# A change to a kernel

A Trainium2 kernel in raw Bass. Each change is traced through the code before it is run; then its result is given, and at the end why.

## The inputs

From the reference program:

~~~python
kernel_name = 'mk_macaron_d2_jaxref_r8_782ae7'
~~~

The reference program's inputs, by name, type and shape:

~~~text
L0_attn_hidden_states: float32 [1, 1024, 256]
L0_attn_Wq: float32 [256, 256]
L0_attn_Wk: float32 [256, 256]
L0_attn_Wv: float32 [256, 256]
L0_attn_Wo: float32 [256, 256]
L0_attn_learnable_bias: float32 [32, 128]
L0_attn_softmax_offset: float32 [32]
L0_ffn_gate_cp: float32 [2033]
L0_ffn_up_cp: float32 [2033]
L0_ffn_down_cp: float32 [2033]
L1_attn_w_q: float32 [256, 2048]
L1_attn_w_kv: float32 [256, 1024]
L1_attn_w_dense: float32 [2048, 256]
L1_ffn_w_gate_up: float32 [2048, 256]
L1_ffn_w_proj: float32 [256, 1024]
~~~

## The kernel

This version passes the check below. Parts that the changes do not touch are left out, as marked.

~~~python
import struct
from contextlib import ExitStack
import numpy as np
import concourse.bass as bass
from concourse import mybir
F32 = mybir.dt.float32
F32R = mybir.dt.float32r
BF16 = mybir.dt.bfloat16
F16 = mybir.dt.float16
U8 = mybir.dt.uint8
U32 = mybir.dt.uint32
ALU = mybir.AluOpType
ACT = mybir.ActivationFunctionType
AX_X = mybir.AxisListType.X
P = 128
S = 1024
D = 256
TB = S // P
KT = D // P
HALF = 512
INTER = 1024
MT = INTER // P
# ... lines 23 to 34 left out
STRIP_ROWS = 32
SEQ = 3 * BAND
STRIP = SEQ - STRIP_ROWS
H1 = 16
GR = 4
DH = 128
SCALE1 = DH ** -0.5
# ... lines 42 to 58 left out
def shape_constants():
# ... lines 60 to 78 left out
    btab = np.concatenate([hi, hi, lo], axis=1).transpose(1, 0, 2).reshape(ROWS, 2 * P).copy()
# ... lines 80 to 84 left out
    fr = np.outer(np.arange(S, dtype=np.float32), inv).astype(np.float32)
    c, s = np.cos(fr.astype(np.float64)), np.sin(fr.astype(np.float64))
    rope = np.repeat(np.stack([c.T, s.T]), H0, axis=1).transpose(1, 0, 2).reshape(P, 2 * S).astype(np.float32)
    ident = np.eye(P, dtype=np.float32)
# ... lines 89 to 91 left out
    return {"c_gtab": gtab, "c_btab": btab, "c_mask_in": mask_in, "c_mask_dn": mask_dn,
            "c_rope": rope, "c_ident": ident, "c_causal": causal, "c_flip": flip}
# ... lines 94 to 98 left out
def element_bytes(dt):
    return {F32: 4, F32R: 4, BF16: 2, F16: 2, U32: 4}[dt]
def build(nc, a):
    ctx = ExitStack()
    with ctx:
        def sem(name):
            return ctx.enter_context(nc.semaphore(name))
        class Zone:
            def __init__(self, at):
                self.at = at
            def __call__(self, name, shape, dt):
# ... lines 110 to 112 left out
                t = nc.alloc_sbuf_tensor_at(name, shape, dt, offset=self.at)
                self.at += -(-n * element_bytes(dt) // 32) * 32
# ... lines 115 to 117 left out
        pair = [ctx.enter_context(nc.psum_tensor(f"pair{i}", [P, 2 * HALF], F32)) for i in range(4)]
        keep = Zone(16512)
        X = keep("X", [P, TB, D], F32)
        xn = keep("xn", [P, TB, D], F32)
        ln_zone = keep.at
        lnH = keep("lnH", [P, KT, S], F32R)
        lnL = keep("lnL", [P, KT, S], F32R)
        ident_t = keep("ident", [P, P], F32)
        ident = ident_t[:, :]
# ... lines 127 to 137 left out
        zone_a = keep.at
        za = Zone(zone_a)
        W0 = za("W0", [P, 3, 2, KT * INTER], F32R)
        zone_z = za.at
        za = Zone(zone_a)
        WQ1 = za("WQ1", [P, 2, KT, H1 * DH], F32R)
        zone_wkv = za.at
        WKV1 = za("WKV1", [P, 2, KT, 2 * GR * DH], F32R)
        assert za.at <= zone_z
# ... lines 147 to 149 left out
        WO1 = z("WO1", [P, 2, H1, D], F32R)
        zone_f = z.at
# ... lines 152 to 158 left out
        sqa_at = z.at
        sqa = z("sqa", [P, S], F32)
        OT = z("OT", [P, KT, S], F32)
        zone_q = z.at
        w_raw = z("w_raw", [P, 2, 2048], F32)
        assert z.at <= 229344, z.at
# ... lines 165 to 170 left out
        assert z.at <= zone_f
# ... lines 172 to 176 left out
        assert z.at <= 229344
# ... lines 178 to 182 left out
        assert z.at <= 229344
        seq_dram = nc.dram_tensor("seq_dram", (3, NSEQ, SEQ), BF16, kind="Internal").ap()
        z = Zone(zone_z)
        MT3 = z("MT3", [3 * GH, 2, S], BF16)
        oS = z("oS", [P, S], F32)
        zone_kt = z.at
        KT3 = z("KT3", [P, 3, GH, S], BF16)
        QT0 = z("QT0", [P, GH, S], BF16)
        zone_v = z.at
# ... lines 192 to 194 left out
        assert z.at <= zone_f
        V9 = z("V9", [P, TB, H0, D0], F32)
        stripS = z("stripS", [P, GH, HALF], F32)
        AH, AL = (Zone(zone_kt + 2 * GH * S * i)(f"A{i}", [P, KT, S], F32R) for i in (0, 2))
# ... lines 199 to 205 left out
        zone_pt = z.at
        PT = z("PT", [P, 4, GH, HALF], F32)
        zone_w = z.at
# ... lines 209 to 216 left out
        assert z.at <= 229344, z.at
# ... lines 218 to 223 left out
        assert z.at <= 229344, z.at
        z = Zone(ln_zone)
        QT2 = z("QT2", [P, 2, GH, S], BF16)
        assert z.at <= ln_zone + 16384
        wa_raw = Zone(zone_z)("wa_raw", [P, KT, 4 * D], F32)
        z = Zone(zone_kt + 2 * GH * S)
        WQK = z("WQK", [P, 2, KT, 2, D], F32R)
        WV = z("WV", [P, 2, KT, D], F32R)
        assert z.at <= zone_kt + 6 * GH * S
        rope = Zone(zone_v)("rope", [P, 2, S], F32)
# ... lines 234 to 245 stand in the diff
        den1 = z("den1", [P, 2], F32)
        rec1 = z("rec1", [P, 4], F32)
        assert z.at <= 229344, z.at
        ACC1 = xn[:, :, :].rearrange("p t d -> p (t d)").rearrange("p (k s) -> p k s", k=KT)
        causal = Zone(sqa_at)("causal", [P, P], F32)
        s = {}
        for name in ("cst_in ident_in cst pool_cst off_in sp_mask_dn sp_gc sp_gp sp_gh sp_g2 sp_gl sp_gt sp_bt sp_mask sp_a sp_b sp_pred sp_hi sp_lo ln_stats ln_aggr "
# ... lines 253 to 259 stand in the diff
        xh_in = [sem(f"xh_in{i}") for i in range(2)]
        strip_s = [sem(f"strip_s{i}") for i in range(GH)]
        qk_in = [sem(f"qk_in{i}") for i in range(3)]
        qk_out = [sem(f"qk_out{i}") for i in range(2)]
        qk_first = sem("qk_first")
# ... lines 265 to 270 stand in the diff
        NORM_AFTER = [1, 3, 4, None]
        AT_SUMS, AT_BACK, AT_ADD, AT_STATS, AT_APPLY, AT_TURN = MT + 3, MT + 4, MT + 4, MT + 5, MT + 6, MT + 7
        OUT_BANKS = [5, 0, 2, 3]
        QUANT_AT = {5: (0, 1), 6: (2,), 7: (3,), 8: (4,), 9: (5,)}
        def a_turn(half):
            return 8 + 4 * half
# ... lines 277 to 282 left out
        PIECES = [(0, slice(0, NCHUNK // 2)), (1, slice(0, NCHUNK // 2)), (0, slice(NCHUNK // 2, NCHUNK)), (1, slice(NCHUNK // 2, NCHUNK)),
                  (2, slice(0, NCHUNK))]
# ... lines 285 to 298 left out
        for ib in range(TB):
            j0 = max(0, (ib + 1) * P - HALF)
            TILES1.append((ib, 0, j0, (ib + 1) * P - j0))
            for c, j in enumerate(range(0, j0, HALF)):
                TILES1.append((ib, c + 1, j, min(HALF, j0 - j)))
# ... lines 304 to 312 left out
        UNITS2 = [(half, jb) for half in range(2) for jb in range(4 * half + 4)]
        NU = len(UNITS2)
        def unit_columns(u):
            half, jb = UNITS2[u]
            i0 = max(HALF * half, P * jb)
# ... lines 318 to 334 left out
        def band_of(u):
            i0, ni = unit_columns(u)
            at = i0 - P * UNITS2[u][1]
            return min(2 * P - at, ni), at
# ... lines 339 to 344 left out
        def pair_of(n):
            return pair[n % 3 if n < 8 else n % 2]
# ... lines 347 to 362 left out
        def wait_ring(eng, use):
            i = at_ring[use] - 3
            if i < 0:
                eng.wait_ge(s["s1_max"], GH * N1)
            else:
                kind, n, h = RING[i]
                if kind == "s":
                    eng.wait_ge(s["s1_max"], n + 1)
                elif kind == "m":
                    eng.wait_ge(s["m_ev"], 2 * n + h + 1)
                else:
                    eng.wait_ge(s["on"], 2 * n + h + 1)
        M_OPS = 6
        UNITS = ((1, 0), (0, 0), (1, 1), (0, 1))
        def unit_pair(u):
            return pair[(2, 3, 0, 1)[u]]
        STEPS = H1 * TB
        RT = []
        ORDER = [7, 0, 6, 1, 5, 2, 4, 3]
        def block_of(n):
            return ORDER[n % TB]
# ... lines 384 to 387 left out
        def kv_part(t, part):
            kind, i = KV[t]
            return KH1[:, part, i // 2, HALF * (i % 2):HALF * (i % 2 + 1)] if kind == "k" else VH1[:, part, i, :]
        def layer1_part(c, part):
            if c < 2:
                return WO1[:, part, 8 * c:8 * (c + 1), :].rearrange("p e n -> p (e n)")
            if c == 2:
                return WKV1[:, part, :, :].rearrange("p k n -> p (k n)")
# ... lines 396 to 409 stand in the diff
        def xn_row(n, i):
            return XN_AT[i] if n == 5 else i
        def dense_at(n):
            if n >= STEPS:
# ... lines 414 to 428 stand in the diff
        def sums_bank(f, tc):
            return bank[4] if (f, tc) == (3, 1) else bank[2 * tc]
        def count_rt(use):
            return sum(1 for u in RT[:at_rt[use] + 1] if u[0] == use[0])
        def rt_bank(use):
            return bank[(4, 5, 3)[at_rt[use] % 3]]
        def wait_rt_bank(eng, use):
            i = at_rt[use] - 3
# ... lines 437 to 443 stand in the diff
            xv = a["hidden"][0].rearrange("(t p) d -> p t d", p=P)
            sp.dma_start(X[:, 0:4, :], xv[:, 0:4, :]).then_inc(xh_in[0], 16)
            sp.dma_start(gtab[:, :], a["c_gtab"]).then_inc(s["sp_gt"], 16)
            sp.dma_start(cprow[:, 0, :], a["cp"][0]).then_inc(w0_in[0], 16)
            sp.dma_start(ident, a["c_ident"]).then_inc(s["ident_in"], 16)
# ... lines 449 to 457 left out
            for rows, src in ((slice(0, H0), bc), (slice(H0, NSEQ), a["band_rows"][0:GH])):
                sp.dma_start(seq[rows, 0:2 * P], src[:, P - 1, :]).then_inc(s["seq_in"], 16)
                sp.dma_start(seq[rows, 2 * P:LSEQ], src[:, 0, P + 1:2 * P]).then_inc(s["seq_in"], 16)
# ... lines 461 to 488 left out
            def load_heads(g, cols, done):
                heads = slice(GH * g, GH * (g + 1))
                to_q = queries(g)
                for r in range(3):
                    src = qk_dram[1, :, :, heads, cols].rearrange("a j h t -> (a j) h t")
                    sp.dma_start(KT3[24 * r:24 * (r + 1), g % 3, :, cols], src).then_inc(done, 16)
                    n = D0 * (3 - r)
                    src = qk_dram[0, r:3, :, heads, cols].rearrange("a j h t -> (a j) h t")
                    sp.dma_start(to_q[24 * r:24 * r + n, :, cols], src).then_inc(done, 16)
                    if r:
                        src = qk_dram[0, 0:r, :, heads, cols].rearrange("a j h t -> (a j) h t")
                        sp.dma_start(to_q[24 * r + n:24 * (r + 1), :, cols], src).then_inc(done, 16)
            def load_group(g):
# ... lines 502 to 507 left out
                load_heads(g, slice(0, S), qk_in[g % 3])
# ... lines 509 to 531 left out
            for half in range(2):
# ... lines 533 to 540 left out
                load_heads(0, slice(HALF * half, HALF * (half + 1)), (qk_first, qk_in[0])[half])
# ... lines 542 to 560 left out
            for c in range(5):
                if c >= 2:
                    sp.wait_ge(s["w1_lo"], c - 1)
                src = [a["w_dense"][0:8 * P, :].rearrange("(e p) n -> p e n", p=P), a["w_dense"][8 * P:16 * P, :].rearrange("(e p) n -> p e n", p=P),
                       a["w_kv"].rearrange("(k p) n -> p k n", p=P), a["w_q"][0:P, :], a["w_q"][P:2 * P, :]][c]
                dst = w_raw[:, c % 2, :]
                if c == 2:
                    dst = dst.rearrange("p (k n) -> p k n", k=2)
# ... lines 569 to 574 stand in the diff
                sp.dma_start(ov[:, ORDER[tb], :], X[:, ORDER[tb], :]).then_inc(s["out"], 16)
            sp.wait_ge(s["out"], 16 * TB)
        @block.gpsimd
        def _(pool):
            pool.memset(mhalf[:, :], -0.5).then_inc(s["pool_cst"], 1)
            pool.memset(ones[:, :], 1.0).then_inc(s["pool_cst"], 1)
# ... lines 581 to 590 left out
            def squares(g, n):
                for t in range(2 * MT):
                    pool.wait_ge(s["sq"], 2 * MT * g + t + 1)
                    cols = sqa[:, HALF * (t // MT):HALF * (t // MT + 1)]
                    if g == 1 and t == 2 * MT - 1:
                        pass
                    elif t % MT == 0:
                        pool.tensor_scalar(cols, sq[:, t % 2, :], 1.0, 0.0, ALU.mult, ALU.add).then_inc(s["sqa"], 1)
                    else:
                        pool.wait_ge(s["sqa"], 2 * MT * g + t)
                        pool.tensor_tensor(cols, cols, sq[:, t % 2, :], ALU.add).then_inc(s["sqa"], 1)
# ... lines 602 to 611 left out
            for i in range(2, 5):
                m, cols = PIECES[i]
                pool.wait_ge(w0_in[m], 16)
                pool.tensor_tensor(cprow[:, m, cols], gtab[:, cols], cprow[:, m, cols], ALU.mult).then_inc(s["sp_gp"], 1)
            norm_half(0, 1)
            def quantise(c):
# ... lines 618 to 623 left out
                pool.tensor_scalar(q_s[:, :], q_sum[:, :], 1.0 / QG, QMIN, ALU.mult, ALU.max).then_inc(s["q_ops"], 1)
                pool.wait_ge(s["q_ops"], b + 1)
                pool.tensor_scalar(q_t[:, :], q_s[:, :], 257.0 / 512.0, None, ALU.mult).then_inc(s["q_ops"], 1)
                pool.wait_ge(s["q_ops"], b + 2)
                pool.tensor_tensor(groups(q_hi), groups(q_abs), wide(q_t[:, :]), ALU.subtract).then_inc(s["q_ops"], 1)
# ... lines 629 to 634 left out
                pool.tensor_tensor(groups(q_hi), groups(q_lo), wide(q_s[:, :]), ALU.mult).then_inc(s["q_ops"], 1)
                pool.wait_ge(s["q_ops"], b + 5)
                pool.tensor_tensor(q_lo[:, :], q_hi[:, :], q_abs[:, :], ALU.subtract).then_inc(s["q_ops"], 1)
# ... lines 638 to 641 left out
                pool.tensor_tensor(q_lo[:, :], q_hi[:, :], q_sign[:, :], ALU.mult).then_inc(s["q_ops"], 1)
# ... lines 643 to 656 left out
            for tb in range(TB):
                pool.tensor_scalar(MX[:, :, tb, :, 2], offs, 1.0, 0.0, ALU.mult, ALU.add).then_inc(s["pool_cst"], 1)
# ... lines 659 to 670 left out
            for g in range(NG):
# ... lines 672 to 674 left out
                pool.tensor_scalar(V32[:, g % 2, :, :, 0:D0], V9[:, :, GH * g:GH * (g + 1), :], 1.0, 0.0, ALU.mult, ALU.add).then_inc(s["vst"], 1)
                if g == 0:
                    pool.wait_ge(s["vst"], 1)
                    pool.wait_ge(s["m_ops"], M_OPS)
                    pad_rows(2)
                    pool.wait_ge(s["pads"], 6)
                if 1 <= g < 7:
                    quantise(g - 1)
# ... lines 683 to 692 stand in the diff
        def _(act):
            def copy(out, in_):
                return act.activation(out, in_, ACT.Copy)
            def chunk_high(j):
                m, c = CHUNKS[j]
                act.wait_ge(s["sp_pred"], j + 1)
                copy(W0[:, m, 0, HALF * c:HALF * (c + 1)], bank[chunk_banks(j)[0]]).then_inc(s["sp_hi"], 1)
            def coefficients(i):
                m, cols = PIECES[i]
# ... lines 702 to 705 left out
                copy(gcR[0:SEG_ROWS, m, cols], cprow[:, m, cols]).then_inc(s["sp_gh"], 1)
            def coefficients_third(i):
                m, cols = PIECES[i]
                copy(gcR[2 * SEG_ROWS:ROWS, m, cols], cprow[:, m, cols]).then_inc(s["sp_g2"], 1)
            def turned(out, at, half):
                for hh in range(2):
                    act.wait_ge(s["ln_tr"], at + hh + 1)
                    copy(out[:, hh, HALF * half:HALF * (half + 1)], bank[2 * half + hh]).then_inc(s["ln_hi"], 1)
            def transposed(i, halves=(0, 1)):
                for b in range(2 * halves[0], 2 * halves[-1] + 2):
                    act.wait_ge(s["ln_tr"], 4 * i + b + 1)
                    copy(lnH[:, b % 2, HALF * (b // 2):HALF * (b // 2 + 1)], bank[b]).then_inc(s["ln_hi"], 1)
            def finish(f, tc):
                act.wait_ge(s["down"], 2 * MT * f + MT * (tc + 1))
                for hh in range(2):
                    copy(OT[:, hh, HALF * tc:HALF * (tc + 1)], bank[2 * tc + hh]).then_inc(s["ot"], 1)
            def ffn(f, side=None):
                base, g = 2 * MT * f, f - 2
                n = NORM_AFTER[f]
                for t in range(2 * MT + 1):
# ... lines 726 to 732 left out
                    if t >= 1:
# ... lines 734 to 737 left out
                        copy(hH[:, (base + u) % NHR, :], hf[:, u % 2, :]).then_inc(s["hhi"], 1)
# ... lines 739 to 750 left out
            def attention_weights(i):
# ... lines 752 to 754 left out
                if i < 2:
                    src = src.rearrange("p k (h j) -> p k j h", h=H0)
                    dst = WQK[:, 0, :, i, :].rearrange("p k (j h) -> p k j h", h=H0)
                    act.activation(dst, src, ACT.Copy, scale=(D0 ** -0.5, 1.0)[i]).then_inc(s["wa_hi"], 1)
                else:
                    copy((WV, WOA)[i - 2][:, 0, :, :], src).then_inc(s["wa_hi"], 1)
            def qkv():
                act.wait_ge(s["seq_out"], 16)
                for half in range(2):
                    if half == 0:
                        transposed(TR_OF_SUB[1], (1,))
                    for u in (2 * half, 2 * half + 1):
                        act.wait_ge(s["rt2"], 2 * u + 2)
                        copy(parts[:, u, 0, :, :], rt[:, u, :, :]).then_inc(s["p_hi"], 1)
                    for u in (2 * half, 2 * half + 1):
                        act.wait_ge(s["p_r1"], u + 1)
                        copy(parts[:, u, 1, :, :], rt[:, u, :, :]).then_inc(s["p_mid"], 1)
                    values_out(half)
            def values_out(half):
                for i in range(2 * half, 2 * half + 2):
                    act.wait_ge(s["v_mm"], i + 1)
                    copy(V9[:, 2 * i:2 * i + 2, :, :].rearrange("p t h d -> p (t h d)"), bank[4 + i]).then_inc(s["v9"], 1)
            def maxima(g, half):
# ... lines 778 to 780 left out
                copy(MT3[:, half, 0:HALF], ring_bank(("m", g, half)).bitcast(BF16)[0:3 * GH, 0:HALF]).then_inc(s["m_ev"], 1)
# ... lines 782 to 784 left out
                tok = slice(4 * half, 4 * half + 4)
                act.activation(EO[:, g % 2, tok, :], mt[2][:, tok, :], ACT.Exp).then_inc(s["eo"], 1)
            def attention():
                maxima(0, 0)
                for g in range(NG):
                    for u in range(NU):
# ... lines 791 to 794 left out
                        for k, hs in enumerate(score_tiles(u)):
# ... lines 796 to 798 left out
                            act.activation(PT[:, n % 4, hs[0]:hs[-1] + 1, 0:ni], src, ACT.Exp).then_inc(s["s2_exp"], 1)
# ... lines 800 to 814 left out
            def output_copy(n):
# ... lines 816 to 819 left out
                copy(oS[:, HALF * half:HALF * (half + 1)], bank[ACC]).then_inc(s["acc_ev"], 1)
# ... lines 821 to 827 left out
            def quant_out(c):
                act.wait_ge(s["q_tr"], c + 1)
                src = bank[2 + c % 2].bitcast(BF16)
                if c < 4:
                    copy(WGU1[:, :, 4 * P * c:4 * P * (c + 1)], src.rearrange("p (k n) -> p k n", k=2)).then_inc(s["q_ev"], 1)
                else:
                    copy(WD1[:, :, P * (c - 4):P * (c - 3)], src.rearrange("p (k n) -> p k n", k=8)).then_inc(s["q_ev"], 1)
            def layer1_weights(c):
                act.wait_ge(raw_in[c % 2], 16 * (c // 2 + 1))
                copy(layer1_part(c, 0), w_raw[:, c % 2, :]).then_inc(s["w1_hi"], 1)
            def queries_high(h, c):
                act.wait_ge(s["qp"], 2 * h + c + 1)
                copy(QH1[:, h % 2, 0, HALF * c:HALF * (c + 1)], rt_bank(("q", h, c))).then_inc(s["qp_hi"], 1)
            def grouped():
                def keys_high(t):
                    act.wait_ge(s["k_mm"], t + 1)
                    copy(kv_part(t, 0), kv_bank(t)).then_inc(s["k_hi"], 1)
# ... lines 845 to 849 left out
                    keys_high(t)
                    if t in QUERY_WEIGHTS_AT:
                        layer1_weights(QUERY_WEIGHTS_AT[t])
                for c in range(2):
                    queries_high(0, c)
# ... lines 855 to 865 stand in the diff
                        q = (n - CT_LAG) // 4
                        h = q // 2
                        act.wait_ge(s["pv1"], n - CT_LAG + 1)
# ... lines 869 to 887 stand in the diff
                        for h, c in q_at(n):
                            queries_high(h, c)
            def beside_ffn0(t):
                if t == 6:
                    transposed(TR_OF_SUB[0], (1,))
                if 10 <= t < 14:
                    attention_weights(t - 10)
# ... lines 895 to 929 left out
            copy(OT[:, 0, HALF:S], bank[2]).then_inc(s["ot"], 1)
        @block.tensor
        def _(pe):
# ... lines 933 to 937 left out
            def ln(part, k, lo, n):
                return (lnH if part == 0 else lnL)[:, k, lo:lo + n]
            def chunk(j):
# ... lines 941 to 946 left out
                to, last = chunk_banks(j), chunk_before(j)
# ... lines 948 to 951 left out
                pe.matmul(bank[to[0]], btabR[:, 0:P], rhs, start=True, stop=True).then_inc(s["sp_a"], 1)
                pe.matmul(bank[to[1]], btabR[:, P:2 * P], rhs, start=True, stop=True).then_inc(s["sp_b"], 1)
# ... lines 954 to 957 left out
            def transposed(th, n=None):
                for hh in range(2):
                    for b in range(4):
                        ins = pe.transpose(bank[2 * th + hh][:, P * b:P * (b + 1)], xn[:, xn_row(n, 4 * th + b), P * hh:P * (hh + 1)], ident)
# ... lines 962 to 984 left out
            def back(f, tc):
# ... lines 986 to 988 left out
                for b in range(2):
                    for q in range(2):
                        for hh in range(2):
                            tb = 2 * b + q
                            ins = pe.transpose(bank[2 * tc + b][:, D * q + P * hh:D * q + P * (hh + 1)],
                                               OT[:, hh, HALF * tc + P * tb:HALF * tc + P * (tb + 1)], ident)
                    ins.then_inc(s["yt"], 1)
            def ffn(f, side=None):
# ... lines 997 to 999 left out
                def gate_up(t):
# ... lines 1001 to 1007 left out
                    if f == 3 and t == 0:
                        pe.wait_ge(s["dn_acc"], 2 * H1)
# ... lines 1010 to 1051 left out
            def qkv():
# ... lines 1053 to 1073 left out
                keep_clock(pair[0][:, 0:HALF], 10)
# ... lines 1075 to 1082 left out
            def look1(i):
                g, h, k = LOOK1[i]
                ib, _, j0, nj = TILES1[k]
# ... lines 1086 to 1091 left out
            def look1_pair(n):
                h0, k = PAIRS[n]
                ib, slot, j0, nj = TILES1[k]
# ... lines 1095 to 1124 left out
            def look2(g, u, k):
# ... lines 1126 to 1141 left out
                jb = UNITS2[u][1]
# ... lines 1143 to 1147 left out
            def look2_bands(g, u, first_k=0, last_k=GH):
# ... lines 1149 to 1151 left out
                n, at = band_of(u)
                if n > 0:
                    for k, hs in enumerate(score_tiles(u)):
                        if not first_k <= k < last_k:
                            continue
                        for j, h in enumerate(hs):
                            for q in range(4):
                                rows = slice(STRIP_ROWS * q, STRIP_ROWS * (q + 1))
# ... lines 1160 to 1163 left out
            def values(n):
# ... lines 1165 to 1167 left out
                half, jb = UNITS2[u]
# ... lines 1169 to 1177 left out
                for h in range(GH):
                    ins = pe.matmul(bank[ACC][32 * h:32 * (h + 1), i0 - HALF * half:i0 - HALF * half + ni], V32[:, g % 2, jb, h, :],
                                    PT[:, n % 4, h, 0:ni], start=(jb == 0), stop=True, skip_group_check=True)
                ins.then_inc(s["pv"], 1)
            def outputs(g, w):
# ... lines 1183 to 1188 left out
                for b in range(4):
                    ins = pe.transpose(ring_bank(use)[:, P * b:P * (b + 1)], oS[:, HALF * w + P * b:HALF * w + P * (b + 1)], ident)
                ins.then_inc(s["otr"], 1)
            def maxima(g, half):
# ... lines 1193 to 1198 left out
                to = ring_bank(use).bitcast(BF16)
                for b in range(4):
                    src = M3[:, 4 * half + b, :, :].rearrange("p h q -> p (h q)")
                    ins = pe.transpose(to[0:3 * GH, P * b:P * (b + 1)], src, identb[:, :])
# ... lines 1203 to 1289 left out
            def make_q(h, c):
                use = ("q", h, c)
                wait_rt_bank(pe, use)
                products(rt_bank(use), lambda p, k: WQ1[:, p, k, DH * h:DH * (h + 1)],
                         lambda p, k: ln(p, k, HALF * c, HALF), PASSES3).then_inc(s["qp"], 1)
            def grouped():
                pe.wait_ge(s["w1_lo"], 3)
                def keys_values(t):
# ... lines 1298 to 1303 left out
                    elif t >= KV_AHEAD + 2:
                        pe.wait_ge(s["k_lo"], t - 1)
                    elif t not in range(8, 12):
                        pe.wait_ge(s["k_lo"], t - 3)
                    to = kv_bank(t)
                    if kind == "k":
                        ins = products(to, lambda p, k: WKV1[:, p, k, DH * (i // 2):DH * (i // 2 + 1)], lambda p, k: ln(p, k, HALF * (i % 2), HALF), PASSES3)
                    else:
                        ins = products(to, lambda p, k: ln(p, k, P * i, P), lambda p, k: WKV1[:, p, k, GR * DH:2 * GR * DH], PASSES3)
                    ins.then_inc(s["k_mm"], 1)
# ... lines 1314 to 1321 left out
                pe.wait_ge(s["k_lo"], 8)
                pe.wait_ge(s["w1_lo"], 5)
                for c in range(2):
                    make_q(0, c)
                pe.wait_ge(s["k_lo"], KV_AHEAD)
                def scores(n):
                    h, ib = n // TB, block_of(n)
                    to = pair[n % 2]
                    if n >= 2:
                        pe.wait_ge(s["sc_exp"], n - 1)
                    if n % TB == 0:
                        pe.wait_ge(s["qp_lo"], 2 * (h + 1))
                    for c in range(1 if ib < 4 else 2):
                        nj = min(HALF, P * (ib + 1) - HALF * c)
                        out = to[:, HALF * c:HALF * c + nj]
                        for i, (l, r) in enumerate(PASSES3):
                            ins = pe.matmul(out, QH1[:, h % 2, l, P * ib:P * (ib + 1)], KH1[:, r, h // (H1 // GR), HALF * c:HALF * c + nj],
                                            start=(i == 0), stop=(i == 2))
                    ins = pe.matmul(to[:, P * ib:P * (ib + 1)], identb[:, :], causalb[:, :], start=False, stop=True, skip_group_check=True)
                    ins.then_inc(s["sc"], 1)
                def dense(b, c):
                    if c == 0:
                        pe.wait_ge(s["ct_lo"], 4 * b + (3 if b == H1 // 2 - 1 else 4))
                    elif c == 2:
                        pe.wait_ge(s["ct_lo"], 4 * b + 4)
                    use = ("d", b, c)
                    wait_rt_bank(pe, use)
                    products(rt_bank(use), lambda p, k: WO1[:, p, 2 * b + k, P * (c % 2):P * (c % 2 + 1)],
                             lambda p, k: CT1[k][:, p, HALF * (c // 2):HALF * (c // 2 + 1)], PASSES3).then_inc(s["dn"], 1)
                for n in range(-1, LAST):
                    if n + 1 < STEPS:
# ... lines 1353 to 1358 left out
                            make_q(h, c)
                    for b, c in dense_at(n):
                        dense(b, c)
                    if n == FIRST_FINAL:
                        final(0)
# ... lines 1364 to 1383 stand in the diff
                        nb = block_of(m) + 1
# ... lines 1385 to 1391 stand in the diff
                pe.wait_ge(s["dn_acc"], 2 * H1 - (0 if half else 2))
                if half:
                    pe.wait_ge(s["x_new"], 4 * TB + 4)
                for b in range(2):
                    if half == 0:
                        wait_rt_bank(pe, ("f", 0, b))
                    to = final_bank(half, b)
                    for q in range(2):
                        for hh in range(2):
                            i = 4 * half + 2 * b + q
                            ins = pe.transpose(to[:, D * q + P * hh:D * q + P * (hh + 1)], ACC1[:, hh, P * i:P * (i + 1)], ident)
# ... lines 1403 to 1425 left out
        def _(dve):
            def constants():
                dve.wait_ge(s["ident_in"], 16)
                dve.wait_ge(s["cst_in"], 16)
                dve.tensor_copy(identb[:, :], ident).then_inc(s["cst"], 1)
# ... lines 1431 to 1442 left out
            def products(i):
                m, cols = PIECES[i]
# ... lines 1445 to 1447 left out
                dve.tensor_tensor(cprow[:, m, cols], gtab[:, cols], cprow[:, m, cols], ALU.mult).then_inc(s["sp_gc"], 1)
            def coefficients(i):
                m, cols = PIECES[i]
                dve.wait_ge(s["sp_gh"], i + 1)
                dve.tensor_tensor(gcR[SEG_ROWS:2 * SEG_ROWS, m, cols], cprow[:, m, cols], gcR[0:SEG_ROWS, m, cols].bitcast(F32),
                                  ALU.subtract).then_inc(s["sp_gl"], 1)
# ... lines 1454 to 1462 left out
            def chunk_low(j):
                m, c = CHUNKS[j]
                dve.wait_ge(s["sp_hi"], j + 1)
                cols = slice(HALF * c, HALF * (c + 1))
                dve.tensor_tensor(W0[:, m, 1, cols], bank[chunk_banks(j)[0]], W0[:, m, 0, cols].bitcast(F32), ALU.subtract).then_inc(s["sp_lo"], 1)
# ... lines 1468 to 1479 left out
            def norm_apply(n, h):
                dve.wait_ge(s["ln_rstd"], 2 * n + h + 1)
                for tb in range(4 * h, 4 * h + 4):
                    dve.tensor_scalar(xn[:, xn_row(n, tb), :], X[:, x_row(n, tb), :], mv[:, tb, 0:1], rstd[:, tb:tb + 1], ALU.subtract, ALU.mult).then_inc(s["ln_xn"], 1)
# ... lines 1484 to 1489 left out
            def transposed(i, halves=(0, 1)):
                for b in range(2 * halves[0], 2 * halves[-1] + 2):
                    dve.wait_ge(s["ln_hi"], 4 * i + b + 1)
                    cols = slice(HALF * (b // 2), HALF * (b // 2 + 1))
                    dve.tensor_tensor(lnL[:, b % 2, cols], bank[b], lnH[:, b % 2, cols].bitcast(F32), ALU.subtract).then_inc(s["ln_lo"], 1)
            def turned(hi, lo, at, half):
                cols = slice(HALF * half, HALF * (half + 1))
                for hh in range(2):
                    dve.wait_ge(s["ln_hi"], at + hh + 1)
                    dve.tensor_tensor(lo[:, hh, cols], bank[2 * half + hh], hi[:, hh, cols].bitcast(F32), ALU.subtract).then_inc(s["ln_lo"], 1)
            def rms(f, tc):
                g = f - 2
                dve.wait_ge(s["rs"], 2 * g + tc + 1)
                dve.tensor_scalar(rms_v[:, 4 * tc:4 * tc + 4], sums_bank(f, tc)[:, 4 * tc:4 * tc + 4], 4.0 / INTER, 4.0 * RMS_EPS, ALU.mult, ALU.add).then_inc(s["rms_v"], 1)
            def add_back(f, tc):
# ... lines 1505 to 1507 left out
                for tb in range(4 * tc, 4 * tc + 4):
                    dve.wait_ge(s["yt"], 4 * f + tb // 2 + 1)
                    out = bank[tb // 2][:, D * (tb % 2):D * (tb % 2 + 1)]
                    to = X[:, x_row(SUB_OF_FFN[f], tb), :]
                    dve.scalar_tensor_tensor(out=to, in0=out, scalar=0.5 if g < 0 else rms_r[:, tb:tb + 1], in1=to,
                                             op0=ALU.mult, op1=ALU.add).then_inc(s["x_new"], 1)
            def ffn(f, side=None):
                base, g = 2 * MT * f, f - 2
                n = NORM_AFTER[f]
                for t in range(2 * MT + 1):
                    if t < 2 * MT:
# ... lines 1519 to 1525 left out
                        dve.tensor_tensor(hf[:, t % 2, :], sil[:, t % 2, :], bank[6 + t % 2], ALU.mult).then_inc(s["h"], 1)
                    for j in chunks_in(f, t):
                        chunk_select(j)
                    if t >= 1:
                        u = base + t - 1
                        dve.wait_ge(s["hhi"], u + 1)
                        dve.tensor_tensor(hL[:, u % NHR, :], hf[:, u % 2, :], hH[:, u % NHR, :].bitcast(F32), ALU.subtract).then_inc(s["hlo"], 1)
# ... lines 1533 to 1546 left out
            def attention_weights(i):
# ... lines 1548 to 1554 left out
                for k in range(KT):
                    dve.scalar_tensor_tensor(out=lo[:, k], in0=src[:, k], scalar=D0 ** -0.5 if i == 0 else 1.0, in1=hi[:, k].bitcast(F32),
                                             op0=ALU.mult, op1=ALU.subtract).then_inc(s["wa_lo"], 1)
            def qkv():
                dve.wait_ge(s["rope_in"], 16)
                def rotate(u):
                    half = UNITS[u][1]
                    cols = slice(HALF * half, HALF * (half + 1))
                    ab = unit_pair(u)[:, :].rearrange("p (b t) -> p b t", b=2)
                    dve.wait_ge(s["qk_mm"], u + 1)
                    dve.tensor_tensor(rt[:, u, :, :], ab, rope[:, 0, cols].unsqueeze(1).broadcast_to([P, 2, HALF]), ALU.mult).then_inc(s["rt1"], 1)
                    if u:
                        dve.wait_ge(s["rt2"], 2 * u)
                    for b in range(2):
                        dve.tensor_tensor(rs[:, b, :], ab[:, 1 - b, :], rope[:, 1, cols], ALU.mult).then_inc(s["rt1"], 1)
                    dve.wait_ge(s["rt1"], 3 * u + 3)
                    for b in range(2):
                        dve.tensor_tensor(rt[:, u, b, :], rt[:, u, b, :], rs[:, b, :], (ALU.subtract, ALU.add)[b]).then_inc(s["rt2"], 1)
                def rest(u):
                    dve.wait_ge(s["p_hi"], u + 1)
                    dve.tensor_tensor(rt[:, u, :, :], rt[:, u, :, :], parts[:, u, 0, :, :], ALU.subtract).then_inc(s["p_r1"], 1)
                def low(u):
                    dve.wait_ge(s["p_mid"], u + 1)
                    dve.tensor_tensor(parts[:, u, 2, :, :], rt[:, u, :, :], parts[:, u, 1, :, :], ALU.subtract).then_inc(s["p_lo_d"], 1)
# ... lines 1579 to 1595 left out
            def maximum(i):
                g, h, k = LOOK1[i]
                ib, slot, j0, nj = TILES1[k]
                out = ring_bank(("s", i, 0))[:, 0:nj]
                mx = MX[:, g, ib, h, slot:slot + 1]
# ... lines 1601 to 1609 left out
            def maximum_pair(n):
                h0, k = PAIRS[n]
                ib, slot, j0, nj = TILES1[k]
                dve.wait_ge(s["s1"], 2 * n + 2)
                src = pair_of(n)[:, :].rearrange("p (h j) -> p h j", h=2)[:, :, 0:nj]
                dve.tensor_reduce(MX[:, 0, ib, h0:h0 + 2, slot], src, AX_X, ALU.max).then_inc(s["s1_max"], 2)
                if h0 == GH - 2 and k in (3, N1 - 1):
                    maxima(0, int(k != 3))
            def maxima(g, half):
                n = 2 * g + half
                b = M_OPS * n
                tok = slice(4 * half, 4 * half + 4)
# ... lines 1622 to 1632 left out
                dve.tensor_tensor(rest, top, M3[:, tok, :, 0], ALU.subtract).then_inc(s["m_ops"], 1)
# ... lines 1634 to 1636 left out
                dve.tensor_tensor(M3[:, tok, :, 2], rest, M3[:, tok, :, 1], ALU.subtract).then_inc(s["m_ops"], 1)
                off = offb[:, GH * g:GH * (g + 1)].unsqueeze(1).broadcast_to([P, 4, GH])
                dve.tensor_tensor(eo, top, off, ALU.add).then_inc(s["m_ops"], 1)
            def outputs(g, w):
# ... lines 1641 to 1643 left out
                tok = slice(4 * w, 4 * (w + 1))
# ... lines 1645 to 1650 left out
                dve.tensor_tensor(dst, o[:, :, :, 0:D0], REC[:, tok, :].unsqueeze(3).broadcast_to([P, 4, GH, D0]), ALU.mult).then_inc(s["on"], 1)
# ... lines 1652 to 1696 left out
            def layer1_weights(c):
                dve.wait_ge(s["w1_hi"], c + 1)
                dve.tensor_tensor(layer1_part(c, 1), w_raw[:, c % 2, :], layer1_part(c, 0).bitcast(F32), ALU.subtract).then_inc(s["w1_lo"], 1)
            def queries_low(h, c):
                dve.wait_ge(s["qp_hi"], 2 * h + c + 1)
                cols = slice(HALF * c, HALF * (c + 1))
                dve.tensor_tensor(QH1[:, h % 2, 1, cols], rt_bank(("q", h, c)), QH1[:, h % 2, 0, cols], ALU.subtract).then_inc(s["qp_lo"], 1)
            def grouped():
                def keys_low(t):
                    dve.wait_ge(s["k_hi"], t + 1)
                    dve.tensor_tensor(kv_part(t, 1), kv_bank(t), kv_part(t, 0), ALU.subtract).then_inc(s["k_lo"], 1)
# ... lines 1708 to 1719 left out
                        layer1_weights(QUERY_WEIGHTS_AT[t])
                for c in range(2):
                    queries_low(0, c)
                def scores(n):
                    ib = block_of(n)
                    dve.wait_ge(s["sc"], n + 1)
# ... lines 1726 to 1735 stand in the diff
                    acc = ACC1[:, c % 2, HALF * (c // 2):HALF * (c // 2 + 1)]
                    src = rt_bank(use)
                    if b == 0:
                        dve.tensor_copy(acc, src).then_inc(s["dn_acc"], 1)
                    else:
                        dve.wait_ge(s["dn_acc"], 4 * (b - 1) + c + 1)
                        dve.tensor_tensor(acc, src, acc, ALU.add).then_inc(s["dn_acc"], 1)
                for n in range(-1, LAST):
                    if 0 <= n < STEPS:
                        scores(n)
                    if n in (0, 1):
                        for t in range(KV_AHEAD + 2 * n, KV_AHEAD + 2 * n + 2):
                            keys_low(t)
# ... lines 1749 to 1765 stand in the diff
                    if 0 <= n - CT_LAG < STEPS and (n - CT_LAG) % 4 == 3:
                        q = (n - CT_LAG) // 4
                        dve.wait_ge(s["ct_hi"], q + 1)
                        cols = slice(HALF * (q % 2), HALF * (q % 2 + 1))
                        ct = CT1[q // 2 % 2]
                        dve.tensor_tensor(ct[:, 1, cols], bank[6 + q % 2], ct[:, 0, cols].bitcast(F32), ALU.subtract).then_inc(s["ct_lo"], 1)
                    for b, c in dense_at(n):
                        accumulate(b, c)
                    if n == FIRST_FINAL:
                        final(0)
                    if n == FIRST_FINAL + 2:
                        norm_apply(5, 0)
                    if n == FINAL_TURN:
                        transposed(TR_OF_SUB[5], (0,))
            def final(half):
                for i in range(4 * half, 4 * half + 4):
                    dve.wait_ge(s["fin_tr"], i // 2 + 1)
                    to = X[:, ORDER[i], :]
                    dve.tensor_tensor(to, final_bank(half, i // 2 % 2)[:, D * (i % 2):D * (i % 2 + 1)], to, ALU.add).then_inc(s["x_new"], 1)
# ... lines 1785 to 1792 left out
            def sequences():
# ... lines 1794 to 1797 left out
                dve.tensor_tensor(seq_r[:, 0:LSEQ], seq[:, 0:LSEQ], seqb[:, 0, 0:LSEQ], ALU.subtract).then_inc(s["seq_ops"], 1)
# ... lines 1799 to 1801 left out
                dve.tensor_tensor(seqb[:, 2, 0:LSEQ], seq_r[:, 0:LSEQ], seqb[:, 1, 0:LSEQ], ALU.subtract).then_inc(s["seq_ops"], 2)
# ... lines 1803 to 1844 left out
            dve.tensor_copy(OT[:, 1, HALF:S], bank[3]).then_inc(s["ot"], 1)
            rms(3, 1)
            add_back(3, 1)
def kernel(**inputs):
# ... lines 1849 to 1851 left out
    rows = control_rows()
# ... lines 1853 to 1856 left out
    arrays = {
        "hidden": x["L0_attn_hidden_states"],
        "cp": np.stack([x[f"L0_ffn_{n}_cp"][rows] for n in ("gate", "up", "down")]),
# ... lines 1860 to 1872 left out
    aps["out"] = nc.dram_tensor("out", (1, S, D), F32, kind="ExternalOutput").ap()
    build(nc, aps)
    return _run(nc, [arrays], core_ids=[0]).results[0]["out"]
~~~

## The check

Each version is built for the chip and then run in the instruction-level simulator with its race detector on. The run must end, and the outputs must be finite and agree with the reference within bounds. A version can fail by a data race, a semaphore race, a deadlock, NaN or inf, wrong values, a read of memory that it has not written, or a refusal by the build. The simulator fills memory that was never written with NaN and refuses most reads of bytes that still belong to an earlier tile.

## Change 1, to the kernel above

~~~diff
--- before.py
+++ after.py
@@ -234,12 +234,14 @@
         qk_dram = nc.dram_tensor("qk_dram", (2, 3, D0, H0, S), BF16, kind="Internal").ap()
         def queries(g):
             return QT2[:, g % 3 - 1, :, :] if g % 3 else QT0[:, :, :]
+        PAIR_BLOCKS, RING_BLOCKS = 9, 24
         z = Zone(zone_f)
         KH1 = z("KH1", [P, 2, GR, S], F16)
         VH1 = z("VH1", [P, 2, TB, GR * DH], F16)
         QH1 = z("QH1", [P, 2, 2, S], F16)
-        P1 = z("P1", [P, 3, S], F32)
-        PT1 = z("PT1", [P, 3, 2, S], F16)
+        P1 = z("P1", [P, 2, PAIR_BLOCKS * P], F32)
+        PS1 = z("PS1", [P, 2, 2 * PAIR_BLOCKS * P], F16)
+        PT1 = z("PT1", [P, RING_BLOCKS, 2 * P], F16)
         CT1 = [Zone(zone_wkv + 8192 * i)(f"CT1_{i}", [P, 2, S], F32R) for i in range(2)]
         mx1 = z("mx1", [P, 2], F32)
         nm1 = z("nm1", [P, 2], F32)
@@ -253,7 +255,7 @@
                      "ln_veps ln_rstd ln_xn ln_tr ln_hi ln_lo x_new gate up silu h hhi hlo down ot yt sq sqa rs rms_v "
                      "rms_r wa_in wa_hi wa_lo rope_in qk_mm v_mm rt1 rt2 p_hi p_r1 p_mid p_lo p_lo_d pads v9 vst m_tr m_ev s1 s1_max m_ops "
                      "eo s2 seq_in seq_ops seq_out s2_exp pv acc_ev otr on wo_mm den quant_in q_out q_in q_sums q_signs q_abs_ q_ops q_tr q_ev w1_hi "
-                     "w1_lo k_mm k_hi k_lo qp qp_hi qp_lo sc sc_mx sc_nm sc_exp tp tp_hi tp_lo pv1 rec_ pn ct_hi ct_lo "
+                     "w1_lo k_mm k_hi k_lo qp qp_hi qp_lo sc sc_mx sc_nm sc_exp pn_hi pn_lo pv1 rec_ ct_hi ct_lo "
                      "dn dn_acc fin_tr out").split():
             s[name] = sem(name)
         w0_in = [sem(f"w0_in{i}") for i in range(3)]
@@ -265,6 +267,7 @@
         m_in = [sem(f"m_in{i}") for i in range(2)]
         strip_t = [sem(f"strip_t{i}") for i in range(2)]
         strip_f = sem("strip_f")
+        pt_in = [sem(f"pt_in{i}") for i in range(8)]
         raw_in = [sem(f"raw_in{i}") for i in range(2)]
         TR_OF_SUB = [0, 1, 3, 4, 5, 6]
         SUB_OF_FFN = [0, 2, 3, 5]
@@ -396,14 +399,14 @@
             return WQ1[:, part, c - 3, :]
         QUERY_WEIGHTS_AT = {8: 4}
         Q_AT = (1, 3)
-        T_LAG, EV_LAG, PV_LAG, CT_LAG = 2, 3, 4, 5
+        HI_LAG, LO_LAG, PV_LAG, CT_LAG = 1, 2, 5, 6
         DENSE_FROM = 2 * TB + CT_LAG + 1
         def q_at(n):
             if n == -1:
                 return [(0, 0), (0, 1)]
             return [(n // TB + 1, Q_AT.index(n % TB))] if n % TB in Q_AT and n < STEPS - TB else []
-        LAST_DENSE = {1: [(H1 // 2 - 1, 0), (H1 // 2 - 1, 1)], 5: [(H1 // 2 - 1, 2)], 6: [(H1 // 2 - 1, 3)]}
-        FIRST_FINAL, FINAL_TURN = STEPS + 2, STEPS + 5
+        LAST_DENSE = {2: [(H1 // 2 - 1, 0), (H1 // 2 - 1, 1)], 6: [(H1 // 2 - 1, 2)], 7: [(H1 // 2 - 1, 3)]}
+        FIRST_FINAL, FINAL_TURN = STEPS + 3, STEPS + 6
         XN_AT = [0, 1, 4, 5, 2, 3, 6, 7]
         def x_row(n, i):
             return ORDER[i] if n == 5 else i
@@ -414,15 +417,34 @@
                 return LAST_DENSE.get(n - STEPS, [])
             k = n - DENSE_FROM
             return [(k // (2 * TB), k % (2 * TB))] if 0 <= k and k % (2 * TB) < 4 and k // (2 * TB) < H1 // 2 else []
-        def tiles_t(m):
-            return range(1 if block_of(m) < 4 else 2)
-        LAST = STEPS + 7
+        def blocks(m):
+            return block_of(m) + 1
+        PT_AT, PT_AFTER, end = [], [], 0
+        for m in range(STEPS):
+            if end + blocks(m) > RING_BLOCKS:
+                end = 0
+            held = [e for e in range(m) if PT_AT[e] < end + blocks(m) and end < PT_AT[e] + blocks(e)]
+            PT_AT.append(end)
+            PT_AFTER.append(held[-1] + 1 if held else 0)
+            end += blocks(m)
+        def exps(m):
+            at = P * blocks(m - 1) if m % 2 else 0
+            return P1[:, m // 2 % 2, at:at + P * blocks(m)]
+        def split(m, part):
+            at = 2 * P * blocks(m - 1) if m % 2 else 0
+            return PS1[:, m // 2 % 2, at + part * P * blocks(m):at + (part + 1) * P * blocks(m)]
+        def split_both(m):
+            at = 2 * P * blocks(m - 1) if m % 2 else 0
+            return PS1[:, m // 2 % 2, at:at + 2 * P * blocks(m)]
+        def turned_blocks(m):
+            return PT1[:, PT_AT[m]:PT_AT[m] + blocks(m), :].rearrange("p b (two q) -> p (b two) q", two=2)
+        def turned_block(m, part, jb):
+            return turned_blocks(m)[:, part * blocks(m) + jb, :]
+        LAST = STEPS + 8
         for n in range(-1, LAST):
             RT += [("q", h, c) for h, c in q_at(n)]
             RT += [("d", b, c) for b, c in dense_at(n)]
             RT += [("f", 0, i) for i in range(2) if n == FIRST_FINAL]
-            if 0 <= n - T_LAG < STEPS:
-                RT += [("t", n - T_LAG, c) for c in tiles_t(n - T_LAG)]
         at_rt = {u: i for i, u in enumerate(RT)}
         def final_bank(half, b):
             return bank[2 + b] if half else rt_bank(("f", 0, b))
@@ -437,7 +459,7 @@
             if i >= 0 and RT[i][0] == "f":
                 eng.wait_ge(s["x_new"], 4 * TB + 2 * RT[i][2] + 2)
             elif i >= 0:
-                eng.wait_ge(s[{"t": "tp_lo", "q": "qp_lo", "d": "dn_acc"}[RT[i][0]]], count_rt(RT[i]))
+                eng.wait_ge(s[{"q": "qp_lo", "d": "dn_acc"}[RT[i][0]]], count_rt(RT[i]))
         block = ctx.enter_context(nc.Block())
         @block.sync
         def _(sp):
@@ -569,6 +591,11 @@
                 elif c < 2:
                     dst = dst.rearrange("p (e n) -> p e n", e=8)
                 sp.dma_start(dst, src).then_inc(raw_in[c % 2], 16)
+            for m in range(STEPS):
+                sp.wait_ge(s["pn_lo"], m + 1)
+                if PT_AFTER[m]:
+                    sp.wait_ge(s["pv1"], PT_AFTER[m])
+                sp.dma_start_transpose(turned_blocks(m), split_both(m)).then_inc(pt_in[m % 8], 16)
             ov = a["out"][0].rearrange("(t p) d -> p t d", p=P)
             for tb in range(TB):
                 sp.wait_ge(s["x_new"], 5 * TB + tb + 1)
@@ -683,10 +710,11 @@
             norm(2)
             norm(3)
             squares(0, 4)
-            for m in range(STEPS):
-                pool.wait_ge(s["rec_"], m + 1)
-                rows = P1[:, m % 3, 0:P * (block_of(m) + 1)]
-                pool.tensor_scalar(rows, rows, rec1[:, m % 4:m % 4 + 1], None, ALU.mult).then_inc(s["pn"], 1)
+            for n in range(STEPS):
+                pool.wait_ge(s["sc_mx"], n + 1)
+                if n >= 2:
+                    pool.wait_ge(s["sc_exp"], n - 1)
+                pool.tensor_scalar(nm1[:, n % 2:n % 2 + 1], mx1[:, n % 2:n % 2 + 1], -SCALE1, 1.0, ALU.mult, ALU.mult).then_inc(s["sc_nm"], 1)
             norm(5)
             squares(1, None)
         @block.scalar
@@ -855,11 +883,11 @@
                 def scores(n):
                     ib = block_of(n)
                     act.wait_ge(s["sc_nm"], n + 1)
-                    if n >= 3:
-                        act.wait_ge(s["tp"], count_rt(("t", n - 3, tiles_t(n - 3)[-1])))
+                    if n >= 4:
+                        act.wait_ge(s["pn_lo"], n - 3)
                     if n >= 2:
                         act.wait_ge(s["rec_"], n - 1)
-                    act.activation(P1[:, n % 3, 0:P * (ib + 1)], pair[n % 2][:, 0:P * (ib + 1)], ACT.Exp,
+                    act.activation(exps(n), pair[n % 2][:, 0:P * (ib + 1)], ACT.Exp,
                                    bias=nm1[:, n % 2:n % 2 + 1], scale=SCALE1, accum_out=den1[:, n % 2:n % 2 + 1]).then_inc(s["sc_exp"], 1)
                 for n in range(-1, LAST):
                     if 0 <= n - CT_LAG < STEPS and (n - CT_LAG) % 4 == 3:
@@ -869,19 +897,16 @@
                         if h >= 2:
                             act.wait_ge(s["dn"], 4 * (h // 2 - 1) + 2 * (q % 2 + 1))
                         copy(CT1[h % 2][:, 0, HALF * (q % 2):HALF * (q % 2 + 1)], bank[6 + q % 2]).then_inc(s["ct_hi"], 1)
-                    if 0 <= n - EV_LAG < STEPS:
-                        m = n - EV_LAG
-                        for c in tiles_t(m):
-                            use = ("t", m, c)
-                            act.wait_ge(s["tp"], count_rt(use))
-                            if m >= 3:
-                                act.wait_ge(s["pv1"], m - 2)
-                            nb = min(4, block_of(m) + 1 - 4 * c)
-                            copy(PT1[:, m % 3, 0, HALF * c:HALF * c + P * nb], rt_bank(use)[:, 0:P * nb]).then_inc(s["tp_hi"], 1)
                     if n in (0, 1):
                         keys_high(KV_AHEAD + 2 * n)
                     if 0 <= n < STEPS:
                         scores(n)
+                    if 0 <= n - HI_LAG < STEPS:
+                        m = n - HI_LAG
+                        act.wait_ge(s["rec_"], m + 1)
+                        if m >= 4:
+                            act.wait_ge(pt_in[(m - 4) % 8], 16 * ((m - 4) // 8 + 1))
+                        act.activation(split(m, 0), exps(m), ACT.Copy, scale=rec1[:, m % 4:m % 4 + 1]).then_inc(s["pn_hi"], 1)
                     if n in (0, 1):
                         keys_high(KV_AHEAD + 2 * n + 1)
                     if n >= 0:
@@ -1364,20 +1389,11 @@
                     if n == FINAL_TURN:
                         pe.wait_ge(s["sc_exp"], STEPS)
                         norm_half(5, 0)
-                    if 0 <= n - T_LAG < STEPS:
-                        m = n - T_LAG
-                        pe.wait_ge(s["pn"], m + 1)
-                        for c in tiles_t(m):
-                            use = ("t", m, c)
-                            wait_rt_bank(pe, use)
-                            for b in range(min(4, block_of(m) + 1 - 4 * c)):
-                                ins = pe.transpose(rt_bank(use)[:, P * b:P * (b + 1)], P1[:, m % 3, HALF * c + P * b:HALF * c + P * (b + 1)], ident)
-                            ins.then_inc(s["tp"], 1)
                     if 0 <= n - PV_LAG < STEPS:
                         m = n - PV_LAG
                         if m == 0:
                             pe.wait_ge(s["k_lo"], 16)
-                        pe.wait_ge(s["tp_lo"], count_rt(("t", m, tiles_t(m)[-1])))
+                        pe.wait_ge(pt_in[m % 8], 16 * (m // 8 + 1))
                         if m % 4 == 0 and m >= 8:
                             pe.wait_ge(s["ct_lo"], m // 4 - 1)
                         grp = m // TB // (H1 // GR)
@@ -1385,7 +1401,7 @@
                         to = bank[6 + (m // 4) % 2][:, P * (m % 4):P * (m % 4 + 1)]
                         for jb in range(nb):
                             for i, (l, r) in enumerate(PASSES3):
-                                ins = pe.matmul(to, VH1[:, l, jb, DH * grp:DH * (grp + 1)], PT1[:, m % 3, r, P * jb:P * (jb + 1)],
+                                ins = pe.matmul(to, VH1[:, l, jb, DH * grp:DH * (grp + 1)], turned_block(m, r, jb),
                                                 start=(jb == 0 and i == 0), stop=(jb == nb - 1 and i == 2))
                         ins.then_inc(s["pv1"], 1)
             def final(half):
@@ -1726,10 +1742,6 @@
                     if n >= 2:
                         dve.wait_ge(s["sc_nm"], n - 1)
                     dve.tensor_reduce(mx1[:, n % 2:n % 2 + 1], pair[n % 2][:, 0:P * (ib + 1)], AX_X, ALU.max).then_inc(s["sc_mx"], 1)
-                    dve.wait_ge(s["sc_mx"], n + 1)
-                    if n >= 2:
-                        dve.wait_ge(s["sc_exp"], n - 1)
-                    dve.tensor_scalar(nm1[:, n % 2:n % 2 + 1], mx1[:, n % 2:n % 2 + 1], -SCALE1, None, ALU.mult).then_inc(s["sc_nm"], 1)
                 def accumulate(b, c):
                     use = ("d", b, c)
                     dve.wait_ge(s["dn"], count_rt(use))
@@ -1749,17 +1761,11 @@
                     if 0 <= n - 1 < STEPS:
                         m = n - 1
                         dve.wait_ge(s["sc_exp"], m + 1)
-                        if m >= 4:
-                            dve.wait_ge(s["pn"], m - 3)
                         dve.reciprocal(rec1[:, m % 4:m % 4 + 1], den1[:, m % 2:m % 2 + 1]).then_inc(s["rec_"], 1)
-                    if 0 <= n - EV_LAG < STEPS:
-                        m = n - EV_LAG
-                        for c in tiles_t(m):
-                            use = ("t", m, c)
-                            dve.wait_ge(s["tp_hi"], count_rt(use))
-                            nb = min(4, block_of(m) + 1 - 4 * c)
-                            cols = slice(HALF * c, HALF * c + P * nb)
-                            dve.tensor_tensor(PT1[:, m % 3, 1, cols], rt_bank(use)[:, 0:P * nb], PT1[:, m % 3, 0, cols], ALU.subtract).then_inc(s["tp_lo"], 1)
+                    if 0 <= n - LO_LAG < STEPS:
+                        m = n - LO_LAG
+                        dve.wait_ge(s["pn_hi"], m + 1)
+                        dve.scalar_tensor_tensor(split(m, 1), exps(m), rec1[:, m % 4:m % 4 + 1], split(m, 0), ALU.mult, ALU.subtract).then_inc(s["pn_lo"], 1)
                     if n >= 0:
                         for h, c in q_at(n):
                             queries_low(h, c)
~~~

### Trace

Step 1. The hunks in order.
- Layout: `P1` becomes two slots of 9 blocks, `PS1` (F16) is new, `PT1` becomes a ring of 24 blocks.
- Semaphores: `sc_nm` stays; `tp*` and `pn` go; `pn_hi`, `pn_lo` and eight `pt_in` arrive.
- Lags: `HI_LAG` 1, `LO_LAG` 2, `PV_LAG` 5, `CT_LAG` 6; `LAST_DENSE`, `FIRST_FINAL`, `FINAL_TURN`, `LAST` move by one.
- Helpers `blocks`, `PT_AT`, `PT_AFTER`, `exps`, `split`, `split_both`, `turned_block`; "t" uses leave `RT` and `wait_rt_bank`.
- SP: a loop of `dma_start_transpose` from `PS1` to `PT1`.
- Pool: row scaling goes, the `nm1` computation arrives.
- ACT: `exps(n)` is the output; the PSUM evacuation goes; the scaled copy to `split(m, 0)` arrives.
- PE: transposes go; the values matmul reads `turned_block`.
- DVE: `nm1` goes; `split(m, 1)` is written by a `scalar_tensor_tensor`.

Step 2. Space. Old `P1` + `PT1` = 12288 + 12288 = 24576 bytes. New: 2·1152·4 = 9216, 2·2304·2 = 9216, 24·256·2 = 12288, in all 30720. Growth is 6144 bytes. The start `zone_f` depends on left-out lines, so the total cannot be formed; the assert against 229344 guards it. What else shares this zone is also partly unseen.

Step 3. Ring arithmetic. `ORDER` gives block counts 8,1,7,2,6,3,5,4. `PT_AT`: m0 0–8, m1 8–9, m2 9–16, m3 16–18, m4 18–24, m5 0–3 (after 1), m6 3–8 (after 1), m7 8–12 (after 3), m8 12–20 (after 5), m9 20–21 (after 5), m10 0–7 (after 7), m11 7–9 (after 8). Each pair is 9 blocks, so `P1` and `PS1` slots fit: 18·128 = 2304 columns. SP waits `pv1` for the last holder, and PE finishes matmuls in program order, so earlier holders are done. `PT1` is safe.

Step 4. Deadlock? DMA 8 needs PV(4), which PE runs at n=9 and which needs only DMA 4. ACT's copy 12 at n=13 needs DMA 8. DMA 11 needs PV(7) at PE n=12, while the first waiters on DMA 11 are PE and ACT, both at n=16. No cycle among the printed waits.

Step 5. Semaphore sharing. `pt_in[m % 8]` is used by m and m+8. Could both be in flight? DMA m+8 follows `pn_lo` m+9, hence copy m+8, which comes after copy m+4 on ACT, which waited `pt_in[m % 8]` to 16·(m//8+1). DMA m has fully landed before DMA m+8 is issued. The count is unambiguous.

Step 6. Small operands. `rec1` slot m%4: overwritten at DVE n=m+1 after its wait for `sc_exp` m+1; `exps(m)` had waited `pn_lo` m-3, so `lo(m-4)` is done, and with it the ACT copy of m-4, which `lo(m-4)` waited for; closed. `den1`: ACT waits `rec_` n-1. `nm1`: Pool waits `sc_exp` n-1 and `sc_mx` n+1, and `mx1` rewrites wait `sc_nm` n-1. Pool touches only SBUF here. `split(m, 1)` is written from `exps(m)` and `split(m, 0)`, both SBUF, start partition 0. F16 is a two-byte dtype, and only SP transposes in the printed loop, which suits the Trainium skill's DMA page (HWDGE, SBUF destination, one transposing stream). The blockwise reading of the 3-D destination is consistent with `part * blocks(m) + jb`; the Trainium skill does not state that layout.

Step 7. `P1` reuse. Slot `m // 2 % 2`: m=4,5 and m=8,9 share slot 0. m=4 has blocks 0–6, m=5 blocks 6–9, m=8 blocks 0–8. So `exps(8)` overwrites blocks 6 and 7 of m=5, not only those of m=4. The wait is `act.wait_ge(s["pn_lo"], n - 3)` = 5, covering m=0..4 only. Is the read by `lo(5)` ordered another way? ACT also waits `sc_nm` 9, so Pool saw `sc_mx` 9, the reduction of step 8 at DVE n=8. `lo(5)` was issued at DVE n=7, ahead of it on a strict FIFO queue. ACT's own copy 5 is covered with it, since `lo(5)` waited `pn_hi` 6. The missing count is made up by the queue order.

Step 8. `PS1` reuse, with the same changing split. In units of 128 columns, m=4: `split(4,·)` 0–12. m=5: offset 2·6 = 12, so `split_both(5)` is 12–18. m=8: `split(8,0)` 0–8 and `split(8,1)` 8–16. Therefore `split(8,1)` overlaps 12–16 of the source of transpose 5. Who makes the write wait for that DMA read? ACT's copy 8 waits `pt_in[(m - 4) % 8]`, which is `pt_in[4]` at 16: transpose 4. The writer is DVE `lo(8)`, which waits only `dve.wait_ge(s["pn_hi"], m + 1)` = 9. The wait on `pt_in[5]` is in copy 9, which gives `pn_hi` 10. That is one too late.

Step 9. Is there an indirect order, as in step 7? `lo(8)` runs at DVE n=10, after `scores(10)` waited `sc` 11. PE issues `scores(10)` at its n=9, before PV(4); the newest PV ahead of it is PV(3), so PE has waited `pt_in` 0..3. PE first waits `pt_in[5]` for PV(5) at n=10, after `scores(11)`. DVE at n=9 takes `ct_hi` 1, implying `pv1` 4. ACT copy 8 at n=9 follows `pv1` 4, `sc_nm` 10, `pn_lo` 6, `rec_` 8 and `rec_` 9: none needs transpose 5. Queries made at PE n=9 follow at most PV(4). `dense_at` starts at 23. SP does not report to DVE before a DMA completes.

`pn_lo` 6 only allows transpose 5 to be issued. The completion of transpose 4 does not imply that of 5, and the DMA page says completions are not FIFO and nothing orders DMAs across engines. So transpose 5's read and `lo(8)`'s write are unordered.

Step 10. Other trips. m=4 over m=0,1: `split(4,·)` is 0–12 inside m=0's 0–16, whose DMA is waited for; m=5 at 12–18 covers m=0 and m=1, both waited. Sound. m=10 (7 blocks): `split(10,1)` is 7–14, and m=7 lies at 10–18; the wait is only for transpose 6. The same fault, repeating at 16, 18 and so on, whenever the new first member is longer than the old.

Step 11. Weighing. The ring, the counts and the waits around `nm1` close. The `PS1` reuse at m=8 lacks any order between a DMA read and a DVE write on 4 blocks. In time the transfer may well have ended, so values may be right, but a race detector that goes by ordering should report it. Forecast: a data race on `PS1`, met first at `lo(8)` against transpose 5. A build refusal over space or the transpose's form is the lesser possibility.

Verdict before the run: it fails with a data race (chance of passing: 12 in 100).

### Result

The version deadlocked.

~~~text
DeadlockException: Deadlock detected!
simulate(): machine quiescent with 46 timeline(s) still parked — deadlock:
  core 0 I-1133: parked on SemWait { wait: SyncWait { sync_type: semaphore, id: 193, ant_name: Some("sc_mx"), wait_mode: sem_ge_imm, wait_value: Some(3), wait_reg: None }, receive_overhead_ns: 8 }
  core 0 I-14628: parked on SemWait { wait: SyncWait { sync_type: semaphore, id: 187, ant_name: Some("k_hi"), wait_mode: sem_ge_imm, wait_value: Some(16), wait_reg: None }, receive_overhead_ns: 7 }
  core 0 I-2964: parked on SemWait { wait: SyncWait { sync_type: semaphore, id: 199, ant_name: Some("rec_"), wait_mode: sem_ge_imm, wait_value: Some(1), wait_reg: None }, receive_overhead_ns: 8 }
  core 0 I-476: parked on SemWait { wait: SyncWait { sync_type: semaphore, id: 197, ant_name: Some("pn_lo"), wait_mode: sem_ge_imm, wait_value: Some(1), wait_reg: None }, receive_overhead_ns: 0 }
  core 0 I-9207: parked on SemWait { wait: SyncWait { sync_type: semaphore, id: 195, ant_name: Some("sc_exp"), wait_mode: sem_ge_imm, wait_value: Some(3), wait_reg: None }, receive_overhead_ns: 29 }
[cut]
~~~

## Trying a fix

ACT is parked on `rec_` 1, DVE on `k_hi` 16, SP on `pn_lo` 1, PE on `sc_exp` 3 and Pool on `sc_mx` 3; the rest is cut. At n=1 the new ACT copy of step 0 waits for `rec_` 1 ahead of `keys_high(KV_AHEAD + 2 * n + 1)`, whose increment is likely the sixteenth. DVE at n=1 runs both `keys_low` calls before reciprocal 0, so each engine waits for the other. The copy must follow that `keys_high`; this keeps DVE's order. Separately, step 8's race stands: `split(8, 1)` overlaps transpose 5's source. Each even copy must also await transpose m-3, before either part of the new pair is written. The same slip in `P1` gets an explicit count: an even n waits for `pn_lo` n-2.

~~~diff
--- before.py
+++ after.py
@@ -885,5 +885,5 @@
                     act.wait_ge(s["sc_nm"], n + 1)
                     if n >= 4:
-                        act.wait_ge(s["pn_lo"], n - 3)
+                        act.wait_ge(s["pn_lo"], n - 2 - n % 2)
                     if n >= 2:
                         act.wait_ge(s["rec_"], n - 1)
@@ -902,4 +902,6 @@
                     if 0 <= n < STEPS:
                         scores(n)
+                    if n in (0, 1):
+                        keys_high(KV_AHEAD + 2 * n + 1)
                     if 0 <= n - HI_LAG < STEPS:
                         m = n - HI_LAG
@@ -907,7 +909,7 @@
                         if m >= 4:
                             act.wait_ge(pt_in[(m - 4) % 8], 16 * ((m - 4) // 8 + 1))
+                            if m % 2 == 0:
+                                act.wait_ge(pt_in[(m - 3) % 8], 16 * ((m - 3) // 8 + 1))
                         act.activation(split(m, 0), exps(m), ACT.Copy, scale=rec1[:, m % 4:m % 4 + 1]).then_inc(s["pn_hi"], 1)
-                    if n in (0, 1):
-                        keys_high(KV_AHEAD + 2 * n + 1)
                     if n >= 0:
                         for h, c in q_at(n):
~~~

`keys_high` no longer depends on reciprocal 0, so DVE can pass `k_hi` 16 and raise `rec_` 1. The added wait of copy m needs transpose m-3; its `pn_lo` comes from DVE at n=m-1, and its `pv1` count from PE by n=m-2, both earlier than ACT n=m+1. No new cycle appears. The transposes have not yet run, so their blockwise layout, and the memory shared behind left-out lines, remain the main risks. Chance of passing: 76 in 100.

The patched version passed the check.

The run confirms that no cycle is left; no run tested the `PS1` wait or the `P1` count alone, and the patched version was not run on a chip. The patch cures the deadlock. The try's "same slip in `P1`" is false: step 7 shows DVE's queue order there. That count adds no order: the wait for `sc_nm` n+1 already puts `exps(n)` after `lo(n-3)`. The try's "Each even copy must also await transpose m-3" is also too strong: at m=4, 6, 12 or 14 the new first member is no longer than the old, so the `PS1` wait orders more there than the memory needs. Moving DVE's reciprocal ahead of `keys_low` could also break the cycle.

## Why change 1 failed

The rule comes from the code and a skill page: a wait in one engine's stream blocks what follows it, and the Trainium skill's TensorE page calls ACT and DVE strict FIFO. The original had the same `keys_low` order, but ACT's first `rec_` wait came in `scores(2)`, after all the key copies. A chip would hang too, on every schedule.

The trace in hindsight. Step 4 went wrong. It asked "Deadlock?" but followed only the transposes and closed with "No cycle among the printed waits". The unmoved `keys_high(KV_AHEAD + 2 * n + 1)` after the added copy was never traced, nor was DVE's `for t in range(KV_AHEAD + 2 * n, KV_AHEAD + 2 * n + 2)` ahead of the reciprocal. Writing both streams out for n=1 closes the loop whatever `KV_AHEAD` is.

Step 11 then ranked a later race first, though the cycle stops the run before m=8.

The race of steps 8 and 9 recounts correctly, but no run showed it, since the deadlock came first. The patched version orders it: copy 8 also waits for transpose 5, and `split(8, 1)` follows copy 8 through `pn_hi`. A wait on DVE ahead of `split(m, 1)` would have served as well, because `split(8, 0)` lies within the source of transpose 4.

To carry over. When a change inserts a wait into one engine's stream ahead of work that another engine waits for, write out both engines' streams for the first iterations, including unchanged neighbours such as one-off work at n=0 and n=1, and check that nothing after the new wait is needed by the instruction that would satisfy it, or by anything ahead of that instruction in its own stream.
